# Filler transposes on the tensor engine around the first items and the lead-in score matmuls

A Trainium2 kernel in raw Bass, reviewed for correctness before it was run.

## The reference

~~~python
import numpy as np
import jax
import jax.numpy as jnp
def _softmax(x, axis=-1):
    return jax.nn.softmax(x, axis=axis)
def _gelu(x):
    return jax.nn.gelu(x, approximate=True)
def _silu(x):
    return jax.nn.silu(x)
def _sigmoid(x):
    return jax.nn.sigmoid(x)
def _layernorm(x, axis=-1, eps=1e-05):
    m = jnp.mean(x, axis=axis, keepdims=True)
    v = jnp.var(x, axis=axis, keepdims=True)
    return (x - m) / jnp.sqrt(v + eps)
def _scatter_add(tgt, idx, src, axis=0):
    return tgt.at[idx].add(src)
def _segment_sum(src, seg, n):
    return jax.ops.segment_sum(src, seg, n)
kernel_name = 'mk_seq_preln_d1_jaxref_r8_f9361c'
def setup_inputs(seed: int=0):
    np.random.seed(seed)
    _w = jnp.asarray
    def _L0_attn_setup():
        import jax, jax.numpy as jnp
        import numpy as np
        HIDDEN = 512
        N_HEADS = 32
        N_KV_HEADS = 8
        HEAD_DIM = HIDDEN // N_HEADS
        N_REP = N_HEADS // N_KV_HEADS
        KV_DIM = N_KV_HEADS * HEAD_DIM
        def _kaiming_uniform(key, out_f, in_f):
            bound = 1.0 / np.sqrt(in_f)
            return jax.random.uniform(key, (out_f, in_f), jnp.float32, -bound, bound)
        def bitnet_linear(x, weight, scale_param):
            s = jnp.maximum(jnp.mean(jnp.abs(weight), axis=1), 1e-08)
            binary_w = jnp.sign(weight / s[:, None])
            y = jnp.einsum('bsi,oi->bso', x, binary_w)
            y = y * (s * scale_param)[None, None, :]
            return jnp.nan_to_num(y, nan=0.0, posinf=1000000.0, neginf=-1000000.0)
        key = jax.random.key(seed)
        ks = jax.random.split(key, 5)
        return {'hidden_states': jax.random.normal(ks[0], (1, 256, HIDDEN), jnp.float32), 'q_weight': _kaiming_uniform(ks[1], HIDDEN, HIDDEN), 'q_scale': jnp.ones((HIDDEN,), jnp.float32), 'k_weight': _kaiming_uniform(ks[2], KV_DIM, HIDDEN), 'k_scale': jnp.ones((KV_DIM,), jnp.float32), 'v_weight': _kaiming_uniform(ks[3], KV_DIM, HIDDEN), 'v_scale': jnp.ones((KV_DIM,), jnp.float32), 'o_weight': _kaiming_uniform(ks[4], HIDDEN, HIDDEN), 'o_scale': jnp.ones((HIDDEN,), jnp.float32)}
    _L0_attn_in = _L0_attn_setup()
    def _L0_ffn_setup():
        import jax, jax.numpy as jnp
        import numpy as np
        HID, INTER = (512, 1792)
        B, S = (2, 256)
        def _binary_diff_weight(w, base):
            d = w - base
            coeff = jnp.mean(jnp.abs(d))
            return base + coeff * jnp.sign(d)
        key = jax.random.key(seed)
        ks = jax.random.split(key, 7)
        return {'hidden_states': jax.random.normal(ks[0], (B, S, HID), dtype=jnp.float32), 'w1': jax.random.normal(ks[1], (INTER, HID), dtype=jnp.float32) * 0.02, 'mean_w1': jax.random.normal(ks[2], (INTER, HID), dtype=jnp.float32) * 0.02, 'w2': jax.random.normal(ks[3], (HID, INTER), dtype=jnp.float32) * 0.02, 'mean_w2': jax.random.normal(ks[4], (HID, INTER), dtype=jnp.float32) * 0.02, 'w3': jax.random.normal(ks[5], (INTER, HID), dtype=jnp.float32) * 0.02, 'mean_w3': jax.random.normal(ks[6], (INTER, HID), dtype=jnp.float32) * 0.02}
    _L0_ffn_in = _L0_ffn_setup()
    _d = {'L0_attn_hidden_states': _L0_attn_in['hidden_states'], 'L0_attn_q_weight': _L0_attn_in['q_weight'], 'L0_attn_q_scale': _L0_attn_in['q_scale'], 'L0_attn_k_weight': _L0_attn_in['k_weight'], 'L0_attn_k_scale': _L0_attn_in['k_scale'], 'L0_attn_v_weight': _L0_attn_in['v_weight'], 'L0_attn_v_scale': _L0_attn_in['v_scale'], 'L0_attn_o_weight': _L0_attn_in['o_weight'], 'L0_attn_o_scale': _L0_attn_in['o_scale'], 'L0_ffn_w1': _L0_ffn_in['w1'], 'L0_ffn_mean_w1': _L0_ffn_in['mean_w1'], 'L0_ffn_w2': _L0_ffn_in['w2'], 'L0_ffn_mean_w2': _L0_ffn_in['mean_w2'], 'L0_ffn_w3': _L0_ffn_in['w3'], 'L0_ffn_mean_w3': _L0_ffn_in['mean_w3']}
    _x0 = _d['L0_attn_hidden_states']
    _d['L0_attn_hidden_states'] = jax.random.normal(jax.random.fold_in(jax.random.key(seed), 1), (4, 512, 512), dtype=_x0.dtype)
    del _x0
    return _d
def reference(L0_attn_hidden_states, L0_attn_q_weight, L0_attn_q_scale, L0_attn_k_weight, L0_attn_k_scale, L0_attn_v_weight, L0_attn_v_scale, L0_attn_o_weight, L0_attn_o_scale, L0_ffn_w1, L0_ffn_mean_w1, L0_ffn_w2, L0_ffn_mean_w2, L0_ffn_w3, L0_ffn_mean_w3):
    def _L0_attn_ref(hidden_states, q_weight, q_scale, k_weight, k_scale, v_weight, v_scale, o_weight, o_scale):
        import jax, jax.numpy as jnp
        import numpy as np
        HIDDEN = 512
        N_HEADS = 32
        N_KV_HEADS = 8
        HEAD_DIM = HIDDEN // N_HEADS
        N_REP = N_HEADS // N_KV_HEADS
        KV_DIM = N_KV_HEADS * HEAD_DIM
        def _kaiming_uniform(key, out_f, in_f):
            bound = 1.0 / np.sqrt(in_f)
            return jax.random.uniform(key, (out_f, in_f), jnp.float32, -bound, bound)
        def bitnet_linear(x, weight, scale_param):
            s = jnp.maximum(jnp.mean(jnp.abs(weight), axis=1), 1e-08)
            binary_w = jnp.sign(weight / s[:, None])
            y = jnp.einsum('bsi,oi->bso', x, binary_w)
            y = y * (s * scale_param)[None, None, :]
            return jnp.nan_to_num(y, nan=0.0, posinf=1000000.0, neginf=-1000000.0)
        b, s, _ = hidden_states.shape
        q = bitnet_linear(hidden_states, q_weight, q_scale)
        k = bitnet_linear(hidden_states, k_weight, k_scale)
        v = bitnet_linear(hidden_states, v_weight, v_scale)
        q = q.reshape(b, s, N_HEADS, HEAD_DIM).transpose(0, 2, 1, 3)
        k = k.reshape(b, s, N_KV_HEADS, HEAD_DIM).transpose(0, 2, 1, 3)
        v = v.reshape(b, s, N_KV_HEADS, HEAD_DIM).transpose(0, 2, 1, 3)
        k = jnp.repeat(k, N_REP, axis=1)
        v = jnp.repeat(v, N_REP, axis=1)
        scores = jnp.einsum('bhqd,bhkd->bhqk', q, k) / np.sqrt(HEAD_DIM)
        attn = jax.nn.softmax(scores, axis=-1)
        out = jnp.einsum('bhqk,bhkd->bhqd', attn, v)
        out = out.transpose(0, 2, 1, 3).reshape(b, s, HIDDEN)
        return bitnet_linear(out, o_weight, o_scale)
    def _L0_ffn_ref(hidden_states, w1, mean_w1, w2, mean_w2, w3, mean_w3):
        import jax, jax.numpy as jnp
        import numpy as np
        HID, INTER = (512, 1792)
        B, S = (2, 256)
        def _binary_diff_weight(w, base):
            d = w - base
            coeff = jnp.mean(jnp.abs(d))
            return base + coeff * jnp.sign(d)
        W1 = _binary_diff_weight(w1, mean_w1)
        W2 = _binary_diff_weight(w2, mean_w2)
        W3 = _binary_diff_weight(w3, mean_w3)
        gate = jnp.einsum('bsh,ih->bsi', hidden_states, W1)
        up = jnp.einsum('bsh,ih->bsi', hidden_states, W3)
        h = jax.nn.silu(gate) * up
        return jnp.einsum('bsi,hi->bsh', h, W2)
    x = L0_attn_hidden_states
    x = x + _L0_attn_ref(_layernorm(x, axis=-1), L0_attn_q_weight, L0_attn_q_scale, L0_attn_k_weight, L0_attn_k_scale, L0_attn_v_weight, L0_attn_v_scale, L0_attn_o_weight, L0_attn_o_scale)
    x = x + _L0_ffn_ref(_layernorm(x, axis=-1), L0_ffn_w1, L0_ffn_mean_w1, L0_ffn_w2, L0_ffn_mean_w2, L0_ffn_w3, L0_ffn_mean_w3)
    return x
_drawn_inputs = setup_inputs
def setup_inputs(seed=0):
    import zlib
    import numpy as np
    out = dict(_drawn_inputs(seed))
    spreads = {'L0_attn_q_scale': (1.0, 0.6),
     'L0_attn_k_scale': (1.0, 0.6),
     'L0_attn_v_scale': (1.0, 0.6),
     'L0_attn_o_scale': (1.0, 0.6)}
    factors = {'L0_attn_q_weight': 8.0,
     'L0_attn_k_weight': 8.0,
     'L0_attn_v_weight': 4.312,
     'L0_attn_o_weight': 4.518,
     'L0_ffn_w1': 5.988,
     'L0_ffn_mean_w1': 7.202,
     'L0_ffn_w2': 5.87,
     'L0_ffn_mean_w2': 7.137,
     'L0_ffn_w3': 5.883,
     'L0_ffn_mean_w3': 7.153}
    for name, (base, spread) in spreads.items():
        noise = np.random.default_rng([zlib.crc32(name.encode()), seed]).standard_normal(out[name].shape)
        drawn = base * np.exp(spread * noise) if base else spread * noise
        out[name] = jnp.asarray(drawn.astype(out[name].dtype))
    for name, factor in factors.items():
        out[name] = (out[name] * factor).astype(out[name].dtype)
    return out
~~~

## The kernel before

This version passed the check below.

Parts that the change does not touch are left out, as marked.

~~~python
import numpy as np
import concourse.bass as bass
from concourse import mybir
from contextlib import ExitStack
FP32 = mybir.dt.float32
FP32R = mybir.dt.float32r
BF16 = mybir.dt.bfloat16
I32 = mybir.dt.int32
I8 = mybir.dt.int8
ALU = mybir.AluOpType
ACT = mybir.ActivationFunctionType
AX = mybir.AxisListType
P = 128
BATCH, SEQ, HID = 4, 512, 512
HEADS, KV_HEADS = 32, 8
HEAD_DIM = HID // HEADS
REP = HEADS // KV_HEADS
GROUPS = BATCH * KV_HEADS
INTER = 1792
KT = HID // P
TT = SEQ // P
NT = BATCH * TT
IT = INTER // P
KTILE, VTILE, QT, OT = 0, 1, 2, 6
WTILES = 10
BIT_IN = 768
EPS = 1e-5
FLT_MAX = float(np.finfo(np.float32).max)
GUARD = 1e6
SHIFT_MAX = 3e38
ROWS = 3 * HEAD_DIM
SHIFTED = ROWS + 2
HALF = 64
J_ORDER = (0, 2, 1, 3)
RING3 = (4, 5, 7)
ITEMS = (KTILE, QT, QT + 1, VTILE, QT + 2, QT + 3)
VALUES = ITEMS.index(VTILE)
STORED = tuple(i for i in range(len(ITEMS)) if i != VALUES)
SLICES = KV_HEADS * TT
LATER = (None, 2, 0, 0)
XT_AT, SPLIT_AT, STATS_AT, AGGR_AT = 0, 1, 18, 22
NORM_AT = (24, 25, 27, 28)
ITEM_AT = tuple(5 + 3 * i for i in range(len(ITEMS)))
GUARD_LAG, PRED_LAG = 2, 4
VT_AT = 19
STORE_AT = (8, 12, 16, 20, 24)
TOKENS_AT = (4, 8)
SELECT_AT = (0, 4, 8)
ITEM_PIECES = {2: (4, 0), 3: (4, 1), 10: (5, 0), 11: (5, 1)}
INVERT_AT, ATTENDED_AT = 27, 12
PROJECT_AT = (22, 24, 26, 28)
FULL_AT = {126: 0, 127: 1}
HSEQ = SEQ // 2
DIFF_AT = tuple(range(8, 113, 8))
SIGN_LAG = 2
Q_RING = 3
V_SLOTS = 3
# ... lines 58 to 62 left out
Y_RING = 2
RING, RING_HERE = 5, 4
class Chain:
# ... lines 66 to 71 left out
    def enter(self, i, per):
        self.saved, self.per = self.base + self.k, per
        self.base, self.k = self.saved + i * per, 0
    def leave(self, times):
        assert self.k == self.per, (self.k, self.per)
        self.base, self.k = self.saved + times * self.per, 0
def decoder_layer(nc, x, q_w, q_s, k_w, k_s, v_w, v_s, o_w, o_s, w1, m1, w2, m2, w3, m3, out):
    ctx = ExitStack()
    def sem(name):
        return ctx.enter_context(nc.semaphore(name))
    def sems(name, n):
        return [sem(f"{name}{i}") for i in range(n)]
    def region(scope):
        return lambda name, shape, dt=FP32: scope.enter_context(nc.sbuf_tensor(name, shape, dt))
    q_dram = nc.dram_tensor("q_stack", [BATCH, 4, 2, P, SEQ], FP32, kind="Internal").ap()
    k_dram = nc.dram_tensor("k_stack", [GROUPS, ROWS, SEQ], FP32, kind="Internal").ap()
    u_dram = nc.dram_tensor("weighted_values", [BATCH, KT, 2 * REP, 2 * HEAD_DIM, SEQ], FP32, kind="Internal").ap()
    rec_dram = nc.dram_tensor("reciprocals", [BATCH, HEADS, SEQ], FP32, kind="Internal").ap()
    x1_dram = nc.dram_tensor("residual", [NT, P, HID], FP32, kind="Internal").ap()
    keep = region(ctx)
    ident = keep("ident", [P, P])
    ident16 = keep("ident16", [P, P], BF16)
    half = keep("minus_half", [P, NT])
# ... lines 95 to 152 left out
    o_alt = late("o_alt", [P, SEQ])
    st2 = late("st2", [P, TT, 6])
    mv2 = late("mv2", [P, TT, 2])
    ve2 = late("ve2", [P, TT])
    rstd2 = late("rstd2", [P, TT])
    with ExitStack() as scope:
        sb = region(scope)
        sb("below_sgn", [P, 2144])
        sgn = sb("sgn", [P, IT, 3, HID], I8)
    with ExitStack() as scope:
        sb = region(scope)
        gate = sb("gate", [P, SEQ])
        hh = [sb(f"hh{p}", [P, SEQ], FP32R) for p in range(2)]
        hl = [sb(f"hl{p}", [P, SEQ], FP32R) for p in range(2)]
        res = sb("res", [P, TT, HID])
    psum = ctx.enter_context(nc.psum_tensor("psum", [P, 8, 512], FP32))
    BANK = [psum[:, i, :] for i in range(8)]
    x0_in = sems("x0_in", TT)
    x_in = sems("x_in", BATCH)
    w_in = sems("w_in", 4)
    scl_in = sem("scl_in")
    scl_more = sem("scl_more")
    const_ok = sem("const_ok")
    abs_ok = sem("abs_ok")
    wstat_ok = sem("wstat_ok")
    oscale_ok = sem("oscale_ok")
    sgn_ok = sem("sgn_ok")
    sgnT_ok = sem("sgnT_ok")
    signs_ok = sem("signs_ok")
    fac_mm = sem("fac_mm")
    fac_ok = sem("fac_ok")
    stat_ch = sem("stat_ch")
    rstd_ok = sem("rstd_ok")
    dve_ch = sem("dve_ch")
    xn_ok = sem("xn_ok")
    xT_ok = sem("xT_ok")
    xe_ok = sem("xe_ok")
    xh_ok = sem("xh_ok")
    xl_ok = sem("xl_ok")
    q0_mm = sem("q0_mm")
    q_mm = sem("q_mm")
    y0_ok = sem("y0_ok")
    yq_ok = sem("yq_ok")
    mask0_ok = sem("mask0_ok")
    mask_ok = sem("mask_ok")
    yg_ok = sem("yg_ok")
    qh_ok = sem("qh_ok")
    ql_ok = sem("ql_ok")
    part_out = sems("part_out", Q_RING)
    vT_mm = sem("vT_mm")
    v_ok = sem("v_ok")
    slot_in = sems("slot_in", 4)
    slot_init = sem("slot_init")
    first_in = sems("first_in", 2)
    heads_in = sem("heads_in")
    vs_ok = sem("vs_ok")
    s_mm = sem("s_mm")
    s_max = sem("s_max")
    mT_ok = sem("mT_ok")
    sh_hi = sem("sh_hi")
    sh_lo = sem("sh_lo")
    shift_in = sems("shift_in", 4)
    t_mm = sem("t_mm")
    exp_ok = sem("exp_ok")
    pv_mm = sem("pv_mm")
    u_ok = sem("u_ok")
    u_out = sems("u_out", 2)
    fw_in = sems("fw_in", 3)
    fd_ok = sem("fd_ok")
    fsgn_ok = sem("fsgn_ok")
    facc_ok = sem("facc_ok")
    sums_in = sem("sums_in")
    rec_out = sem("rec_out")
    an_in = sem("an_in")
    x_again = sem("x_again")
    rec_ok = sem("rec_ok")
    aT_ok = sem("aT_ok")
    ah_ok = sem("ah_ok")
    al_ok = sem("al_ok")
    o_mm = sem("o_mm")
    oy_ok = sem("oy_ok")
    oeq_ok = sem("oeq_ok")
    omask_ok = sem("omask_ok")
    osel_ok = sem("osel_ok")
    x1_ok = sem("x1_ok")
    x1_out = sem("x1_out")
    c_ch = sem("c_ch")
    ve2_ok = sem("ve2_ok")
    rstd2_ok = sem("rstd2_ok")
    xn2_ok = sem("xn2_ok")
    x2T_mm = sem("x2T_mm")
    fxh_ok = sem("fxh_ok")
    fxl_ok = sem("fxl_ok")
    dtot_ok = sem("dtot_ok")
    ctot_mm = sem("ctot_mm")
    coeff_ok = sem("coeff_ok")
    m_in = sems("m_in", RING)
    w_ok = sem("w_ok")
    wT_mm = sem("wT_mm")
    wT_ok = sem("wT_ok")
    wh_ok = sem("wh_ok")
    wl_ok = sem("wl_ok")
    dh_ok = sem("dh_ok")
    dl_ok = sem("dl_ok")
    g_mm = sem("g_mm")
    u_mm = sem("u_mm")
    silu_ok = sem("silu_ok")
    h_ok = sem("h_ok")
    hh_ok = sem("hh_ok")
    hl_ok = sem("hl_ok")
    d_mm = sem("d_mm")
    res_in = sem("res_in")
    res_ok = sem("res_ok")
    out_done = sem("out_done")
    WEIGHT_SETS = ((KTILE, 3), (QT + 1, 3), (OT, 4))
    SIGN_ORDER = (KTILE, VTILE, QT, QT + 1, QT + 2, QT + 3, OT, OT + 1, OT + 2, OT + 3)
    SIGN_BANK = (6, 7)
    FAC_BANK = (6, 7)
    FIRST_SP, FIRST_POOL, FIRST_ACT = (4 * 16, 8 * 16), (6 * 16, 4 * 16), 2 * 16
    VT_BANK = 6
    WARM = 64
    NI = len(ITEMS)
    LAST_G = GROUPS - 1
    GATE, UP, DOWN = 0, 1, 2
    NORM_STEP = KT + TT
    LAG = 4
    CREDIT = 4
    S_AHEAD = 14
    S_USES = GROUPS * 8
    TOTALS_SLICE, MEANS_SLICE, COEFF_SLICE = 121, 122, 123
    NORM_TILES = (1, 2)
    MEAN_BANK = 0
    def norm_bank(b, n):
        return (6, 7, 6, 7)[n] if isinstance(b, int) else (6, 7, GATE, UP)[n]
    block = ctx.enter_context(nc.Block())
    SLOT_LOADS = 8 * 16
    def loaded(g):
        return SLOT_LOADS * (g // 4 + 1) + (FIRST_SP[g % 4] - SLOT_LOADS if g % 4 < 2 else 0)
    def store_count(c):
        return sum(0 if n == 1 else 48 if n % 5 == 0 else 32 for n in range(c % Q_RING, c + 1, Q_RING))
    def stored(b, i):
        return store_count(5 * b + i)
    def query_scale(t, j):
        return q_s[t * P:(t + 1) * P].rearrange("(h j d) -> j h d", j=2, d=HEAD_DIM)[j]
    def first_heads(eng, g, part, done):
        src = (q_hi, q_hi, q_lo)[part][1]
        for h in range(2):
            r = HALF * h + HEAD_DIM * part
            eng.dma_start(q_slot[g][r:r + HEAD_DIM].bitcast(FP32), src[HALF * g + 32 * h:HALF * g + 32 * (h + 1)].bitcast(FP32)
                          ).then_inc(done, 16)
    def first_keys(eng, g, part, done):
        src = (q_lo, q_hi, q_hi)[part][0]
        for h in range(2):
            r = HALF * h + HEAD_DIM * part
            eng.dma_start(k_slot[g][r:r + HEAD_DIM, :].bitcast(FP32), src[HEAD_DIM * g:HEAD_DIM * (g + 1)].bitcast(FP32)).then_inc(done, 16)
    def load_group(eng, g, s, done):
        b, m, pair = g // KV_HEADS, g % KV_HEADS // 2, g % 2
        for h in range(2):
            heads = slice(HALF * pair + 32 * h, HALF * pair + 32 * (h + 1))
            for part in range(3):
                r = HALF * h + HEAD_DIM * part
                eng.dma_start(q_slot[s][r:r + HEAD_DIM].bitcast(FP32),
                              q_dram[b, m, (0, 0, 1)[part], heads, :].rearrange("(d j) t -> d j t", j=2)).then_inc(done, 16)
            eng.dma_start(k_slot[s][HALF * h:HALF * h + ROWS].bitcast(FP32), k_dram[g]).then_inc(done, 16)
    def beside(g, kt):
        b, at = g // KV_HEADS + 1, 4 * (g % KV_HEADS) + kt
        if b == BATCH:
            return ("project", PROJECT_AT.index(at)) if at in PROJECT_AT else None
        at -= LATER[b]
        if XT_AT <= at < XT_AT + KT:
            return "xT", b, at - XT_AT
        for i in range(len(ITEMS)):
            if 0 <= at - ITEM_AT[i] < 2:
                return "item", b, i, at - ITEM_AT[i]
        if at == VT_AT:
            return "vT", b
        return None
    ring_users = [("max", 0)]
    for g in range(GROUPS):
        for kt in range(TT):
            ring_users += [("score", g, kt, j) for j in J_ORDER[:2]]
            if beside(g, kt):
                ring_users.append(beside(g, kt))
            ring_users += [("score", g, kt, j) for j in J_ORDER[2:]]
            if kt == 1 and g < LAST_G:
                ring_users.append(("max", g + 1))
    ring_place = {user: n for n, user in enumerate(ring_users)}
    def ring_bank(user):
        return RING3[ring_place[user] % len(RING3)]
    def score_number(g, kt, j):
        return 16 * g + 4 * kt + J_ORDER.index(j)
    def ring_free(eng, user):
        n = ring_place[user] - len(RING3)
        if n < 0:
            return
        kind, *which = ring_users[n]
        if kind == "max":
            eng.wait_ge(sh_lo, which[0] + 1)
        elif kind == "score":
            eng.wait_ge(exp_ok, score_number(*which) + 1)
        elif kind == "xT":
            eng.wait_ge(xe_ok, 4 * (which[0] - 1) + which[1] + 1)
        elif kind == "item" and which[2] == 0:
            eng.wait_ge(y0_ok, NI * (which[0] - 1) + which[1] + 1)
        elif kind == "item":
            eng.wait_ge(yq_ok, NI * which[0] + which[1] + 1)
        elif kind == "project":
            eng.wait_ge(oy_ok, which[0] + 1)
        else:
            eng.wait_ge(v_ok, which[0] + 1)
    @block.sync
    def _(sp):
        def load_tokens(b, t0, tiles):
            sp.dma_start(xn[:, t0:t0 + tiles, :], x[b].rearrange("(t p) c -> p t c", p=P)[:, t0:t0 + tiles, :]
                         ).then_inc(x_in[b], 16)
        def store_item(b, i):
            c = 5 * b + i
            hi, lo = q_hi[c % Q_RING][:].bitcast(FP32), q_lo[c % Q_RING][:].bitcast(FP32)
            if i == 0:
                heads = k_dram[KV_HEADS * b:KV_HEADS * (b + 1)]
                sp.wait_ge(qh_ok, c + 1)
                for r in (HEAD_DIM, 2 * HEAD_DIM):
                    sp.dma_start(heads[:, r:r + HEAD_DIM, :], hi).then_inc(part_out[c % Q_RING], 16)
                sp.wait_ge(ql_ok, c + 1)
                sp.dma_start(heads[:, 0:HEAD_DIM, :], lo).then_inc(part_out[c % Q_RING], 16)
            else:
                rows = q_dram[b, ITEMS[STORED[i]] - QT]
                sp.wait_ge(qh_ok, c + 1)
                sp.dma_start(rows[0], hi).then_inc(part_out[c % Q_RING], 16)
                sp.wait_ge(ql_ok, c + 1)
                sp.dma_start(rows[1], lo).then_inc(part_out[c % Q_RING], 16)
        def group_stored(g):
            b, m = g // KV_HEADS, g % KV_HEADS // 2
            for i in (0, 1 + m):
                sp.wait_ge(part_out[(5 * b + i) % Q_RING], stored(b, i))
        def load_tile(e, dst, sources, done):
            for k in range(2):
                sp.dma_start(dst[:, k, :], sources[k][bass.ds(e * P, P), :]).then_inc(done, 16)
            sp.dma_start(dst[:, 2, :].rearrange("p (t c) -> p t c", c=P),
                         sources[2][:, bass.ds(e * P, P)].rearrange("(t p) c -> p t c", p=P)).then_inc(done, 16)
        def load_difference(e, part):
# ... lines 394 to 474 left out
        def sp_group(g):
# ... lines 476 to 497 left out
            if g % 2 == 1 and g // 2 + 1 < IT:
                load_difference(g // 2 + 1, 0)
            elif 0 < g // 2 < IT and g % 2 == 0:
                load_difference(g // 2, 1)
            if b == BATCH - 2 and at == SLICES - 12:
# ... lines 503 to 575 left out
    def _(pool):
        nc.gpsimd.memset(ident[:], 0.0).then_inc(const_ok, 1)
        pool.wait_ge(const_ok, 1)
        nc.gpsimd.affine_select(out=ident[:], in_=ident[:], compare_op=ALU.not_equal, fill=1.0, base=0,
                                pattern=[[-1, P]], channel_multiplier=1).then_inc(const_ok, 1)
        pool.wait_ge(const_ok, 2)
        nc.gpsimd.tensor_copy(ident16[:], ident[:]).then_inc(const_ok, 1)
        nc.gpsimd.memset(half[:], -0.5).then_inc(const_ok, 1)
        nc.gpsimd.memset(ones[:], 1.0).then_inc(const_ok, 1)
# ... lines 585 to 751 left out
    def _(act):
# ... lines 753 to 831 left out
        def beside_out(user):
            kind, b, *which = user
            bank = ring_bank(user)
            if kind == "xT":
                kt = which[0]
                act.wait_ge(xT_ok, 4 * b + kt + 1)
                nc.scalar.activation(xn[:, :, kt * P:(kt + 1) * P], BANK[bank].rearrange("p (t c) -> p t c", c=P),
                                     ACT.Copy).then_inc(xe_ok, 1)
            elif kind == "item":
                scale_item(b, which[0], bank, which[1])
            elif kind == "vT":
                values_out(b, bank)
        def hi_attended(b, kt):
# ... lines 845 to 927 left out
    def _(dve):
# ... lines 929 to 933 left out
        def token_stats(b, t):
            if b == 0:
                dve.wait_ge(x0_in[t], 16)
            elif t == 0:
                dve.wait_ge(x_in[b], 32)
            v.bn_stats(stats[:, TT * b + t, :], xn[:, t, :]).then_inc(stat_ch, 1)
# ... lines 940 to 997 left out
        token_means(1)
        def maxima(nn):
            g, q, jj = nn // 8, nn % 8 // 2, nn % 2
            dve.wait_ge(s_mm, nn + 1)
            pair = psum[:, 2 * jj:2 * jj + 2, :]
            column = nmx[g % 2][:].rearrange("p (h j t) -> p h j t", h=2, j=2)[:, :, jj, q]
# ... lines 1004 to 1089 left out
        def dve_slice(g, kt):
# ... lines 1091 to 1108 left out
                            select_item(b + 1, i)
            if 4 * g + kt == 2:
                select_item(0, 5)
            if kt == 1 and g < LAST_G:
                split_shift(g + 1)
            if b == BATCH - 2 and at == INVERT_AT:
                invert_sums(0)
            if b == BATCH - 1:
                if at - 2 in PROJECT_AT:
                    select_output(PROJECT_AT.index(at - 2))
                if at - 4 in PROJECT_AT:
                    output_stats(PROJECT_AT.index(at - 4))
            if 4 * g + kt == TOTALS_SLICE:
                weight_totals()
            if 4 * g + kt == COEFF_SLICE:
                weight_means()
            if 4 * g + kt in FULL_AT:
                full_weights(FULL_AT[4 * g + kt])
        for nn in range(S_AHEAD):
            maxima(nn)
            if nn in SELECT_AT:
                select_item(0, 2 + SELECT_AT.index(nn))
            if nn == 5:
                weight_scales(2)
                output_scales(slice(OT, WTILES))
            if nn == 9:
                split_shift(0)
        for g in range(GROUPS):
            for kt in range(TT):
                dve_slice(g, kt)
        output_stats(TT - 1)
        second_norm(0, c_chain)
        for e in range(IT):
            if e not in FULL_AT.values():
                full_weights(e)
            if e in NORM_TILES:
                n = 2 * NORM_TILES.index(e)
                lo_norm(0, n)
                lo_norm(0, n + 1)
        def lo_gate_up(done, src, parity):
            for k, w in enumerate((w1T, w3T)):
                dve.wait_ge(wh_ok, done + k + 1)
                v.tensor_tensor(wl[parity][:, k, :], w[:, bass.ds(src, 1), :].rearrange("p o c -> p (o c)"),
                                wh[parity][:, k, :].bitcast(FP32), ALU.subtract).then_inc(wl_ok, 1)
        def dve_tile(b, e, src, nxt, p):
            n = IT * b + e
            dve.wait_ge(silu_ok, CREDIT + n + 1)
            dve.wait_ge(u_mm, n + 1)
            v.tensor_tensor(gate[:], gate[:], BANK[UP], ALU.mult).then_inc(h_ok, 1)
            dve.wait_ge(hh_ok, n + 1)
            v.tensor_tensor(hl[p][:], gate[:], hh[p][:].bitcast(FP32), ALU.subtract).then_inc(hl_ok, 1)
            dve.wait_ge(dh_ok, n + 1)
            v.tensor_tensor(dl[p][:], w2T[:, bass.ds(src, 1), :].rearrange("p o c -> p (o c)"),
                            dh[p][:].bitcast(FP32), ALU.subtract).then_inc(dl_ok, 1)
            if nxt is not None:
                lo_gate_up(2 * (n + 2), nxt, p)
        def results(b):
            dve.wait_ge(d_mm, CREDIT + IT * (b + 1))
            dve.wait_ge(res_in, 16 * (b + 1))
            for t in range(TT):
                v.tensor_tensor(res[:, t, :], BANK[DOWN + t], res[:, t, :], ALU.add).then_inc(res_ok, 1)
        for p in range(2):
            lo_gate_up(2 * p, p, p)
        with dve.Fori(0, BATCH - 1) as b:
            c_chain.enter(b, per_batch)
            for e in range(IT):
                dve_tile(b, e, e, (e + 2) % IT, e % 2)
                if e == 0:
                    invert_sums(b + 1)
                if LAG <= e < LAG + KT:
                    lo_attended(b + 1, e - LAG)
                if LAG <= e + 1 < LAG + KT:
                    attended(b + 1, e + 1 - LAG)
                if LAG + KT <= e < LAG + KT + TT:
                    residual(b + 1, e - LAG - KT, c_chain)
                elif e == LAG + NORM_STEP:
                    second_norm(b + 1, c_chain)
            for kt in range(KT):
                lo_norm(b + 1, kt)
            results(b)
            c_chain.leave(BATCH - 1)
        with dve.Fori(0, IT // 2 - 1) as i:
            for p in range(2):
                dve_tile(BATCH - 1, 2 * i + p, 2 * i + p, 2 * i + p + 2, p)
        for e in range(IT - 2, IT):
            dve_tile(BATCH - 1, e, e, None, e % 2)
        results(BATCH - 1)
    @block.tensor
    def _(pe):
        pe.nop(nofuse=True).then_inc(d_mm, CREDIT)
        mm, tr = nc.tensor.matmul, nc.tensor.transpose
        pe.wait_ge(const_ok, 5)
        def transpose_signs(m):
            n = SIGN_ORDER.index(m)
            pe.wait_ge(sgn_ok, n + 1)
            positive(pe, signs_ok, n - 1)
            for kt in range(KT):
                last = tr(BANK[SIGN_BANK[n % 2]].bitcast(BF16)[:, kt * P:(kt + 1) * P], w_sgn[:, m, kt * P:(kt + 1) * P], ident16[:])
            last.then_inc(sgnT_ok, 1)
        def transpose_tokens(b, kt, bank):
            for t in range(TT):
                last = tr(BANK[bank][:, t * P:(t + 1) * P], xn[:, t, kt * P:(kt + 1) * P], ident[:])
            last.then_inc(xT_ok, 1)
        def project_item(b, i, bank, half=None, first=False, pieces=(0, KT)):
            m = ITEMS[i]
            w = slice(m * P, (m + 1) * P)
            c = slice(0, SEQ) if half is None else slice(HSEQ * half, HSEQ * (half + 1))
            for kt in range(*pieces):
                if first:
                    pe.wait_ge(xl_ok, kt + 1)
                mm(BANK[bank][:, c], signs[:, kt, w], xh[:, kt, c], start=(kt == 0), stop=False)
                last = mm(BANK[bank][:, c], signs[:, kt, w], xl[:, kt, c], start=False, stop=(kt == KT - 1))
            if pieces[1] == KT:
                last.then_inc(q0_mm if half == 0 else q_mm, 1)
        def transpose_values_in(b, bank):
            n = NI * b + VALUES
            pe.wait_ge(yg_ok, n + 1)
            for t in range(TT):
                last = tr(BANK[bank][:, t * P:(t + 1) * P], g_alt[n % 2][:, t * P:(t + 1) * P], ident[:])
            last.then_inc(vT_mm, 1)
        def first_item(i):
            positive(pe, yq_ok, i - 1)
            project_item(0, i, 4 + i % 2)
        def first_item_piece(i, h):
            if h == 0:
                positive(pe, yq_ok, i - 1)
            project_item(0, i, 4 + i % 2, pieces=(KT // 2 * h, KT // 2 * (h + 1)))
        for _ in range(WARM):
            tr(BANK[5][:, 0:P], ident[:], ident[:])
        for m in (KTILE, VTILE):
            transpose_signs(m)
        for t in range(TT):
            if t == 2:
                transpose_signs(QT)
            pe.wait_ge(xn_ok, t + 1)
            for kt in range(KT):
                last = tr(BANK[kt][:, t * P:(t + 1) * P], xn[:, t, kt * P:(kt + 1) * P], ident[:])
                if t == TT - 1:
                    last.then_inc(xT_ok, 1)
        pe.wait_ge(signs_ok, 3)
        project_item(0, 0, 4, first=True)
        first_item(1)
        transpose_signs(QT + 1)
        pe.wait_ge(signs_ok, 4)
        first_item(2)
        transpose_signs(QT + 2)
        transpose_signs(QT + 3)
        first_item(3)
        pe.wait_ge(signs_ok, OT)
        def output_factors():
            pe.wait_ge(oscale_ok, 3)
            pe.wait_ge(signs_ok, WTILES)
            for a in range(2):
                for t in range(KT):
                    last = tr(BANK[FAC_BANK[a]][:, t * P:(t + 1) * P], wstat[:, 3 + a, OT + t:OT + t + 1].to_broadcast([P, P]), ident[:])
                last.then_inc(fac_mm, 1)
        def beside_in(user):
            kind, b, *which = user
            ring_free(pe, user)
            if kind == "project":
                project(0, b, ring_bank(user))
                return
            if kind == "xT":
                if which[0] == 0:
                    pe.wait_ge(xn_ok, TT * (b + 1))
                transpose_tokens(b, which[0], ring_bank(user))
            elif kind == "item":
                if which[0] == 0:
                    pe.wait_ge(xl_ok, KT * (b + 1))
                project_item(b, which[0], ring_bank(user), which[1])
            else:
                transpose_values_in(b, ring_bank(user))
        def scores(nn):
            g, q, jj = nn // 8, nn % 8 // 2, nn % 2
            s = g % 4
            if nn % 8 == 0:
                pe.wait_ge(slot_in[s], loaded(g))
                if g < 2:
                    pe.wait_ge(first_in[g], FIRST_POOL[g])
                if g == 0:
                    pe.wait_ge(heads_in, FIRST_ACT)
            positive(pe, s_max, nn - 1)
            for h in (1, 0):
                rows = slice(HALF * h, HALF * h + ROWS)
                last = mm(BANK[2 * jj + h], q_slot[s][rows, jj, q * P:(q + 1) * P], k_slot[s][rows, :], start=True, stop=True)
            last.then_inc(s_mm, 1)
        def transpose_maxima(g):
            pe.wait_ge(s_max, 8 * g + 8)
            ring_free(pe, ("max", g))
            tr(BANK[ring_bank(("max", g))][0:REP * TT, 0:P], nmx[g % 2][:], ident[:]).then_inc(mT_ok, 1)
        def shifted_scores(g, kt, j):
            s = g % 4
            if kt == 0 and j == 0:
                pe.wait_ge(shift_in[s], 32 * (g // 4 + 1))
            ring_free(pe, ("score", g, kt, j))
            h, jj = divmod(j, 2)
            rows = slice(HALF * h, HALF * h + SHIFTED)
            mm(BANK[ring_bank(("score", g, kt, j))], k_slot[s][rows, kt * P:(kt + 1) * P], q_slot[s][rows, jj, :],
               start=True, stop=True).then_inc(t_mm, 1)
        def weigh_values(g, kt):
            pe.wait_ge(exp_ok, 16 * g + 4 * kt + 4)
            if kt == 0:
                pe.wait_ge(vs_ok, g + 1)
                positive(pe, u_ok, g)
            for j in range(REP):
                last = mm(psum[32 * j:32 * j + 32, 6, :], v_slot[g % V_SLOTS][:, kt, :], probs[kt][:, j, :],
                          start=(kt == 0), stop=(kt == TT - 1))
            last.then_inc(pv_mm, 1)
        def project(b, t, bank):
            if t == 0:
                pe.wait_ge(al_ok, 4 * (b + 1))
                positive(pe, fxl_ok, 4 * b)
            if t >= 2 and not isinstance(b, int):
                pe.wait_ge(oy_ok, 4 * b + t - 1)
            for kt in range(KT):
                mm(BANK[bank], ah[:, kt, t * P:(t + 1) * P], signs_o[:, kt, :], start=(kt == 0), stop=False)
                last = mm(BANK[bank], al[:, kt, t * P:(t + 1) * P], signs_o[:, kt, :],
                          start=False, stop=(kt == KT - 1))
            last.then_inc(o_mm, 1)
        def transpose_norm(b, kt):
            if kt == 0:
                pe.wait_ge(xn2_ok, 4 * (b + 1))
                pe.wait_ge(oy_ok, 4 * (b + 1))
            if kt >= 2:
                if isinstance(b, int):
                    pe.wait_ge(fxl_ok, kt - 1)
                else:
                    pe.wait_ge((silu_ok, h_ok)[kt - 2], CREDIT + IT * b)
            for t in range(TT):
                last = tr(BANK[norm_bank(b, kt)][:, t * P:(t + 1) * P], an[:, t, kt * P:(kt + 1) * P], ident[:])
            last.then_inc(x2T_mm, 1)
        def pe_slice(g, kt):
            n = 8 * g + 2 * kt + S_AHEAD
            shifted_scores(g, kt, J_ORDER[0])
            shifted_scores(g, kt, J_ORDER[1])
            if n < S_USES:
                scores(n)
            if beside(g, kt):
                beside_in(beside(g, kt))
            if n < S_USES:
                scores(n + 1)
            shifted_scores(g, kt, J_ORDER[2])
            shifted_scores(g, kt, J_ORDER[3])
            if kt > 0:
                weigh_values(g, kt - 1)
            elif g > 0:
                weigh_values(g - 1, TT - 1)
            if kt == 1 and g < LAST_G:
                transpose_maxima(g + 1)
            if 4 * g + kt == MEANS_SLICE:
                pe.wait_ge(dtot_ok, 1)
                pe.wait_ge(s_max, S_USES)
                mm(BANK[MEAN_BANK][:, 0:3], ones[:], dtot[:], start=True, stop=True).then_inc(ctot_mm, 1)
        for nn in range(S_AHEAD):
            scores(nn)
            if nn in ITEM_PIECES:
                first_item_piece(*ITEM_PIECES[nn])
            if nn == 5:
                transpose_values_in(0, VT_BANK)
            if 6 <= nn < 10:
                pe.wait_ge(v_ok, 1)
                transpose_signs(OT + nn - 6)
            if nn == 9:
                pe.wait_ge(yq_ok, 5)
                transpose_maxima(0)
            if nn == 12:
                output_factors()
        pe.wait_ge(fac_ok, 2)
        pe.wait_ge(yq_ok, NI)
        for g in range(GROUPS):
            for kt in range(TT):
                pe_slice(g, kt)
        weigh_values(LAST_G, TT - 1)
        pe.wait_ge(u_ok, GROUPS)
        for e in range(IT):
            for k in range(3):
                pe.wait_ge(w_ok, 3 * e + k + 1)
                if e == 1 and k == 0:
                    pe.wait_ge(oy_ok, TT)
                if e >= 2:
                    pe.wait_ge(wT_ok, 3 * (e - 2) + k + 1)
                for t in range(TT):
                    last = tr(BANK[3 * (e % 2) + k][:, t * P:(t + 1) * P], stage[e % RING][:, k, t * P:(t + 1) * P], ident[:])
                last.then_inc(wT_mm, 1)
            if e + 1 in NORM_TILES:
                n = 2 * NORM_TILES.index(e + 1)
                transpose_norm(0, n)
                transpose_norm(0, n + 1)
        pe.wait_ge(wT_ok, 3 * IT)
        def three(o, lhs_hi, lhs_lo, rhs_hi, rhs_lo, first, final):
            mm(o, lhs_hi, rhs_hi, start=first, stop=False)
            mm(o, lhs_hi, rhs_lo, start=False, stop=False)
            return mm(o, lhs_lo, rhs_hi, start=False, stop=final)
        def gate_up(n, p, start=None):
            for k, (bank, used, done) in enumerate(((GATE, silu_ok, g_mm), (UP, h_ok, u_mm))):
                pe.wait_ge(wl_ok, 2 * n + k + 1)
                pe.wait_ge(used, CREDIT + n)
                for kt in range(KT):
                    c = slice(kt * P, (kt + 1) * P)
                    last = three(BANK[bank], wh[p][:, k, c], wl[p][:, k, c], fxh[:, kt, :], fxl[:, kt, :],
                                 kt == 0, kt == KT - 1)
                last.then_inc(done, 1)
        def down(n, p, first, final):
            pe.wait_ge(dl_ok, n + 1)
            pe.wait_ge(hl_ok, CREDIT + n + 1)
            for t in range(TT):
                c = slice(t * P, (t + 1) * P)
                last = three(BANK[DOWN + t], hh[p][:, c], hl[p][:, c], dh[p][:], dl[p][:], first, final)
            last.then_inc(d_mm, 1)
        with pe.Fori(0, BATCH - 1) as b:
            pe.wait_ge(fxl_ok, 4 * (b + 1))
            for e in range(IT):
                gate_up(IT * b + e, e % 2)
                if e == 1:
                    pe.wait_ge(res_ok, CREDIT + 4 * b)
                if e > 0:
                    down(IT * b + e - 1, (e - 1) % 2, e == 1, False)
                if LAG + KT <= e < LAG + KT + TT:
                    project(b + 1, e - LAG - KT, 6 + (e - LAG - KT) % 2)
            for kt in range(KT):
                transpose_norm(b + 1, kt)
            down(IT * (b + 1) - 1, 1, False, True)
        n = IT * (BATCH - 1)
        pe.wait_ge(fxl_ok, 4 * BATCH)
        gate_up(n, 0)
        gate_up(n + 1, 1)
        pe.wait_ge(res_ok, CREDIT + 4 * (BATCH - 1))
        down(n, 0, True, False)
        with pe.Fori(1, IT // 2) as i:
            for p in range(2):
                gate_up(n + 2 * i + p, p)
                down(n + 2 * i + p - 1, 1 - p, False, False)
        down(IT * BATCH - 1, 1, False, True)
    ctx.close()
_INS = ["L0_attn_hidden_states", "L0_attn_q_weight", "L0_attn_q_scale", "L0_attn_k_weight", "L0_attn_k_scale",
        "L0_attn_v_weight", "L0_attn_v_scale", "L0_attn_o_weight", "L0_attn_o_scale",
        "L0_ffn_w1", "L0_ffn_mean_w1", "L0_ffn_w2", "L0_ffn_mean_w2", "L0_ffn_w3", "L0_ffn_mean_w3"]
_OUTS = [((BATCH, SEQ, HID), "float32")]
def kernel(**inputs):
    import numpy as _np
    import concourse.bacc as _bacc
    from concourse import mybir as _mybir
    from concourse.bass_utils import run_bass_kernel_spmd as _run
    nc = _bacc.Bacc("TRN2", target_bir_lowering=False, num_devices=1)
    arrays, args = {}, []
    for name in _INS:
        a = _np.ascontiguousarray(inputs[name])
        arrays[f"in_{name}_dram"] = a
        args.append(nc.dram_tensor(f"in_{name}_dram", a.shape, _mybir.dt.from_np(a.dtype), kind="ExternalInput").ap())
    for i, (shape, dtype) in enumerate(_OUTS):
        dt = _mybir.dt.from_np(_np.dtype(dtype))
        args.append(nc.dram_tensor(f"out_{i}_dram", shape, dt, kind="ExternalOutput").ap())
    decoder_layer(nc, *args)
    r = _run(nc, [arrays], core_ids=[0])
    return r.results[0]["out_0_dram"]
~~~

## The change

The tensor engine's clock drops when it idles, and the stretch from the first projected items to the lead-in scores has many short stalls. A new helper `keep_warm` issues fp32 identity transposes whose result nobody reads: twelve after `first_item(3)`, and four after most of the first twelve score steps. They land in the last 128 columns of bank 7, which the bf16 sign transposes leave unused, so the main loop should start at the warm clock.

~~~diff
--- before.py
+++ after.py
@@ -269,9 +269,9 @@
     SIGN_BANK = (6, 7)
     FAC_BANK = (6, 7)
     FIRST_SP, FIRST_POOL, FIRST_ACT = (4 * 16, 8 * 16), (6 * 16, 4 * 16), 2 * 16
     VT_BANK = 6
-    WARM = 64
+    WARM, KEEP_WARM = 64, 4
     NI = len(ITEMS)
     LAST_G = GROUPS - 1
     GATE, UP, DOWN = 0, 1, 2
     NORM_STEP = KT + TT
@@ -1225,8 +1225,11 @@
             pe.wait_ge(yg_ok, n + 1)
             for t in range(TT):
                 last = tr(BANK[bank][:, t * P:(t + 1) * P], g_alt[n % 2][:, t * P:(t + 1) * P], ident[:])
             last.then_inc(vT_mm, 1)
+        def keep_warm(times):
+            for _ in range(times):
+                tr(BANK[7][:, 3 * P:4 * P], ident[:], ident[:])
         def first_item(i):
             positive(pe, yq_ok, i - 1)
             project_item(0, i, 4 + i % 2)
         def first_item_piece(i, h):
@@ -1253,8 +1256,9 @@
         first_item(2)
         transpose_signs(QT + 2)
         transpose_signs(QT + 3)
         first_item(3)
+        keep_warm(3 * KEEP_WARM)
         pe.wait_ge(signs_ok, OT)
         def output_factors():
             pe.wait_ge(oscale_ok, 3)
             pe.wait_ge(signs_ok, WTILES)
@@ -1362,8 +1366,10 @@
         for nn in range(S_AHEAD):
             scores(nn)
             if nn in ITEM_PIECES:
                 first_item_piece(*ITEM_PIECES[nn])
+            elif nn < 12:
+                keep_warm(KEEP_WARM)
             if nn == 5:
                 transpose_values_in(0, VT_BANK)
             if 6 <= nn < 10:
                 pe.wait_ge(v_ok, 1)
~~~

## The check

The check is the build for the chip, then a run in the instruction-level simulator with its race detector on. The run must end, and the outputs must be finite and agree with the reference within bounds. The ways it can end:

A. it passes
B. a data race: two accesses to the same memory (SBUF, PSUM or DRAM) that nothing orders, a PSUM bank conflict among them
C. a semaphore race: a wait that different increments can meet, or an increment or clear that is not ordered with a wait and can change what the wait sees
D. deadlock or hang: instructions wait on each other for ever, whether the build finds the cycle, the simulator stops, or the run times out
E. NaN or inf turns up in an output or on the way
F. wrong values: finite, but they differ from the reference by more than the check allows
G. a read of memory that was never written or still holds another tile's data, or an access out of bounds
H. the build refuses the kernel: no space, an operand or instruction that the hardware rules do not allow, or a check of the builder such as low-precision accumulation
I. the chip stops the program with an error

## The review, before the run

The change touches only the tensor queue. It adds writes to `BANK[7][:, 3 * P:4 * P]`, with no new wait and no new increment. The question is who else holds bank 7 at each call.

**Users of bank 7 near the change.** `SIGN_BANK = (6, 7)` puts sign tiles n = 1, 3, 5, 7, 9 of `SIGN_ORDER` in bank 7. These are VTILE, QT+1, QT+3, OT+1 and OT+3. `FAC_BANK` uses bank 7 at nn = 12, and `RING3` uses it in the main loop. Another engine evacuates each sign tile and then raises `signs_ok`.

**Bytes.** A sign tile fills 512 bf16 columns, which are fp32 columns 0–255. The filler writes columns 384–511. No byte is shared, so the sign values survive. Disjoint columns are not enough, though. The Trainium skill's PSUM page says that a TensorE write and a VectorE or ScalarE read in the same bank and quadrant collide even at different addresses. The filler covers all 128 partitions, so it covers all four quadrants.

**First call, `keep_warm(3 * KEEP_WARM)`.**
- The queue runs `transpose_signs(QT + 2)` (n = 4, bank 6), `transpose_signs(QT + 3)` (n = 5, bank 7), `first_item(3)`, the filler, and only then `pe.wait_ge(signs_ok, OT)`.
- Evacuation of tile n = 5 is what brings `signs_ok` to 6.
- Before the filler, the strongest sign wait is `positive(pe, signs_ok, n - 1)` at n = 5. Together with the explicit wait it gives `signs_ok >= 4`.
- `first_item(3)` waits for `yq_ok` at 2, which concerns items 0 and 1. It orders the read of tile 5 only if the evacuating engine happens to do that read first, and no visible line says so.
- The filler therefore sits on the wrong side of the wait that would protect it.

**Calls inside the score loop.** nn = 2, 3, 10 and 11 take the `ITEM_PIECES` branch, so the filler runs at nn = 0, 1, 4, 5, 6, 7, 8 and 9.
- At nn = 0, 1, 4, 5, 6 and 7, `signs_ok >= 6` already holds. Tile 5 has left bank 7, and tile 6 (OT) goes to bank 6. These are safe.
- The end of nn = 7 transposes OT+1 (n = 7) into bank 7, after waiting only for `signs_ok >= 6`.
- At nn = 8, `scores(8)` waits for slot loads and `s_max >= 7`. That value depends on score 6, issued before tile 7 was transposed. The visible DVE loop shows no sign evacuation between its maxima. The filler then writes bank 7 with tile 7's read unordered.
- At nn = 9, OT+2 has waited for `signs_ok >= 7`, which covers tiles 0–6. Tile 7's read is still not ordered before the filler.
- Tile 9 goes in at the end of nn = 9, and no filler follows it.

**Checked and safe.**
- `output_factors` at nn = 12 comes after the last filler and waits for `signs_ok` at `WTILES`.
- Ring users of bank 7 come later on the same queue, after `fac_ok` and `yq_ok`.
- Repeated writes with no wait on one queue already occur in the `WARM` loop.
- A start-flagged transpose clears written bits across bank 7, but no accumulation group is open there. Items 0–5 use banks 4 and 5, and the scores use banks 0–3.
- `ident` is ready after `pe.wait_ge(const_ok, 5)`. Shapes and dtypes match the `WARM` call.
- Semaphore counts are unchanged, so no new hang or semaphore race appears.
- Nobody reads the filler, so numerics are unaffected.

The visible tensor code signals and waits by whole banks, and even the 256-column item halves take separate ring places. The filler breaks that discipline. The least trusted place is the twelve transposes before `pe.wait_ge(signs_ok, OT)`, followed by nn = 8 and 9. A pass remains possible if the detector compares bytes only, or if a hidden ordering covers these reads.

Chances: A 25%, B 68%, C 1%, D 1%, E 1%, F 1%, G 1%, H 1%, I 1%.

Forecast: B

## The result

The version failed with a data race.

~~~text
PsumBankConflict: PSUM bank conflict (core 0): Activation READ(psum) and the earlier PE WRITE(psum) both use PSUM bank 7, partitions 0-31, and nothing orders them: the earlier instruction is PE instruction #147 and engine Activation is only synchronized with PE instructions through #128. Two engines may not access one 2048-byte PSUM bank within the same 32-partition quadrant at the same time, reads included and whether or not their bytes overlap (here partitions 0-127 on PE and 0-127 on Activation): the bank is one single-ported RAM per partition and the hardware does not arbitrate. On trn2 the NEFF runs to completion and NRT reports TRAINIUM_NC_ERROR_TYPE_PSUM_COLLISION (NRT_EXEC_COMPLETED_WITH_ERR, code 1004), a colliding read can return corrupted data and a colliding Activation or DVE write is mostly dropped; measured for every pairing of a PE write, an Activation read or write and a DVE read or write in one block, clean across quadrants and across banks. Order the two with a semaphore wait, or put them on different banks. (neuron-cc's scheduler fences such pairs, in a pass concourse does not run; Tile serializes the accesses to each PSUM bank.)
Prior Instruction I-5416 :  PE Matmult out=[dt.float32@psum_set+3968:[[4096, 128], [1, 128]]] in=[dt.float32@ident_set:[[128, 128], [1, 128]], dt.float32@ident_set:[[128, 128], [1, 128]]] start_tensor_calc=True stop_tensor_calc=True is_transpose=True tile_size=(128, 128) tile_position=(0, 0) 
Current Instruction I-1736 : ACT Activation wait:S[sgnT_ok]>=6 out=[dt.float32r@signs_qkv_set+640:[[3072, 128], [768, 4], [1, 128]]] in=[dt.bfloat16@psum_set+7168:[[8192, 128], [1, 512]], 0, 1, 0] func=ActivationFunctionType.Copy  update:S[signs_ok]++1
~~~

## The repair

A later version passed the same check. Against the failing version:

~~~diff
--- before.py
+++ after.py
@@ -1220,21 +1220,22 @@
                 last = mm(BANK[bank][:, c], signs[:, kt, w], xl[:, kt, c], start=False, stop=(kt == KT - 1))
             if pieces[1] == KT:
                 last.then_inc(q0_mm if half == 0 else q_mm, 1)
         def transpose_values_in(b, bank):
             n = NI * b + VALUES
             pe.wait_ge(yg_ok, n + 1)
             for t in range(TT):
                 last = tr(BANK[bank][:, t * P:(t + 1) * P], g_alt[n % 2][:, t * P:(t + 1) * P], ident[:])
             last.then_inc(vT_mm, 1)
-        def keep_warm(times):
+        def keep_warm(times, i):
+            pe.wait_ge(yq_ok, i + 1)
             for _ in range(times):
-                tr(BANK[7][:, 3 * P:4 * P], ident[:], ident[:])
+                tr(BANK[4 + i % 2][:, 0:P], ident[:], ident[:])
         def first_item(i):
             positive(pe, yq_ok, i - 1)
             project_item(0, i, 4 + i % 2)
         def first_item_piece(i, h):
             if h == 0:
                 positive(pe, yq_ok, i - 1)
             project_item(0, i, 4 + i % 2, pieces=(KT // 2 * h, KT // 2 * (h + 1)))
         for _ in range(WARM):
             tr(BANK[5][:, 0:P], ident[:], ident[:])
@@ -1251,19 +1252,19 @@
         pe.wait_ge(signs_ok, 3)
         project_item(0, 0, 4, first=True)
         first_item(1)
         transpose_signs(QT + 1)
         pe.wait_ge(signs_ok, 4)
         first_item(2)
         transpose_signs(QT + 2)
         transpose_signs(QT + 3)
         first_item(3)
-        keep_warm(3 * KEEP_WARM)
+        keep_warm(3 * KEEP_WARM, 2)
         pe.wait_ge(signs_ok, OT)
         def output_factors():
             pe.wait_ge(oscale_ok, 3)
             pe.wait_ge(signs_ok, WTILES)
             for a in range(2):
                 for t in range(KT):
                     last = tr(BANK[FAC_BANK[a]][:, t * P:(t + 1) * P], wstat[:, 3 + a, OT + t:OT + t + 1].to_broadcast([P, P]), ident[:])
                 last.then_inc(fac_mm, 1)
         def beside_in(user):
@@ -1361,20 +1362,20 @@
                 transpose_maxima(g + 1)
             if 4 * g + kt == MEANS_SLICE:
                 pe.wait_ge(dtot_ok, 1)
                 pe.wait_ge(s_max, S_USES)
                 mm(BANK[MEAN_BANK][:, 0:3], ones[:], dtot[:], start=True, stop=True).then_inc(ctot_mm, 1)
         for nn in range(S_AHEAD):
             scores(nn)
             if nn in ITEM_PIECES:
                 first_item_piece(*ITEM_PIECES[nn])
-            elif nn < 12:
-                keep_warm(KEEP_WARM)
+            elif nn < 10:
+                keep_warm(KEEP_WARM, 2 if nn < 2 else 3)
             if nn == 5:
                 transpose_values_in(0, VT_BANK)
             if 6 <= nn < 10:
                 pe.wait_ge(v_ok, 1)
                 transpose_signs(OT + nn - 6)
             if nn == 9:
                 pe.wait_ge(yq_ok, 5)
                 transpose_maxima(0)
             if nn == 12:
~~~

## Why

**The fault.** The lines at fault are these three, in this order of issue:

- `tr(BANK[7][:, 3 * P:4 * P], ident[:], ident[:])`, the body of `keep_warm`
- `keep_warm(3 * KEEP_WARM)`
- `pe.wait_ge(signs_ok, OT)`, which stands one line too late to protect the fillers

`transpose_signs(QT + 3)` has n = 5 in `SIGN_ORDER`, so it writes bank `SIGN_BANK[5 % 2]`, which is 7. Apart from `sgn_ok`, which concerns its input, it waits only for `signs_ok` at 4. `first_item(3)` then waits for `yq_ok` at 2, which concerns items 0 and 1. The twelve fillers follow with no wait of their own. None of these waits says that sign tile 5 has been read out of bank 7.

**The message, decoded.**

- The write at `psum_set+3968` is 7 × 512 + 384, so it is fp32 columns 384–511 of bank 7: the filler.
- The read at `psum_set+7168` in bf16 is 7 × 1024, so it is the start of bank 7. Its output at `signs_qkv_set+640` is 5 × 128, and it waits for `S[sgnT_ok]>=6`. It is the evacuation of QT+3.
- Counting each transpose and matmul as one instruction gives 64 for `WARM`, 8 for two sign tiles, 20 for the token loop with QT, 16 for items 0 and 1, 4 for QT+1, 8 for item 2 and 8 for QT+2 and QT+3. The sum is 128.
- That equals the tool's "only synchronized with PE instructions through #128", so #128 is the last transpose of QT+3. Item 3 takes #129–136 and the fillers take #137–148. Number 147 is the eleventh filler.

The wait on `sgnT_ok` orders the read after #128. Nothing orders the read and the fillers either way. The bytes are disjoint (bf16 columns 0–511 are fp32 columns 0–255), but the rule is per bank and quadrant, and both accesses span all 128 partitions.

**The repair.** Two lines remove the fault together:

- `tr(BANK[4 + i % 2][:, 0:P], ident[:], ident[:])` leaves the sign banks altogether.
- `pe.wait_ge(yq_ok, i + 1)` waits until item i has been read out of its bank.

The call `keep_warm(3 * KEEP_WARM, 2)` uses bank 4 once `yq_ok` is 3. That is the value item 4 itself waits for before it takes bank 4. In the score loop, `2 if nn < 2 else 3` selects bank 4 at nn = 0 and 1, before item 4 starts at nn = 2. It selects bank 5 from nn = 4 to 9, after item 3 is released and before item 5 starts at nn = 10. Later writers of these banks are on the same PE queue. This is a cure: every filler is now ordered after the last earlier read of its bank.

The change of `elif nn < 12` to `elif nn < 10` has no effect. Steps 10 and 11 are keys of `ITEM_PIECES` and never reached that branch.

**What is not settled.** The tool stopped at the first conflict. The fillers at nn = 8 and 9 also had no visible wait for sign tile 7, which is put into bank 7 at the end of nn = 7. Whether hidden code ordered that read is not shown. Moving only the first call below `pe.wait_ge(signs_ok, OT)` would remove the reported pair, but might leave those two (not run). What the added `yq_ok` waits do to the warm clock was not measured.

## On a chip

Yes, whenever a filler and the ScalarE read overlap in time: the PSUM page of the Trainium skill reports error 1004 and mostly wrong data for a read that collides with a TensorE write on one bank and quadrant, at disjoint columns too. Corrupted data here would be the sign matrix of QT+3, so later query projections would be wrong; how often the two would overlap on a chip is not shown.

## The review in hindsight

The forecast was right, and so was the place. The deciding step was: "The filler therefore sits on the wrong side of the wait that would protect it." The review got there by taking the strongest waits before the first call, `signs_ok` at 4 and `yq_ok` at 2, and comparing them with the count of 6 that tile 5's evacuation would give. It also refused the excuse of disjoint columns: "No byte is shared, so the sign values survive. Disjoint columns are not enough, though." The message confirms both points, down to the tile.

The second suspicion, nn = 8 and 9, was never tested, because the run stopped earlier. The case for it stands only as far as the visible code goes.

The argument for the race has no real flaw. Its remarks that "the sign values survive" and that "numerics are unaffected" are too strong for a chip, where a colliding read can return wrong data. The 25% left for a pass rested on a checker that compares bytes only and on hidden ordering, and the run showed neither for this pair.

## What to carry to other kernels

When filler matmuls or transposes are added to PE, treat their output as a full user of its PSUM bank, even if nobody reads it and its columns are free. Find the last earlier access to that bank on ScalarE and on VectorE, read or write, and check that a wait covering it comes before the filler in queue order, at each call. If such a wait stands just after the call, the filler is unordered unless an earlier wait also covers that access. A bank whose release the queue already waits for, as banks 4 and 5 here with `yq_ok`, is a place to consider. Check there that the filler comes after that wait, that the bank holds no result still to be read and no open accumulation group, and that the next ScalarE or VectorE access waits for a PE instruction later than the filler.
